# A change to a kernel

A Trainium2 kernel in raw Bass. Each change is traced through the code before it is run; then its result is given, and at the end why.

## The inputs

The reference program's inputs, by name, type and shape:

~~~text
x: float32 [32, 32, 512]
cond_128: float32 [32, 128]
fside_S_0: float32 [32]
L0_cond_weight: float32 [32, 8, 9]
L0_cond_c_weight: float32 [32, 128]
L0_ffn_gate_w: float32 [512, 8]
L0_ffn_up_w: float32 [512, 1024]
L0_ffn_down_w: float32 [1024, 512]
L0_ffn_fc1_w: float32 [512, 256]
L0_ffn_fc2_w: float32 [256, 512]
L0_ffn_expert_w: float32 [256, 256]
L0_ffn_ln_gamma: float32 [512]
L0_ffn_ln_beta: float32 [512]
L1_cond_W0: float32 [128, 128]
L1_cond_b0: float32 [128]
L1_cond_W1: float32 [128, 128]
L1_cond_b1: float32 [128]
L1_cond_W2: float32 [128, 8]
L1_cond_b2: float32 [8]
L1_cond_weight: float32 [8, 32, 32, 1]
L1_cond_bias_k: float32 [8, 32]
L1_ffn_W: float32 [512, 512]
L1_ffn_b: float32 [512]
L1_ffn_Wq: float32 [256, 512]
L1_ffn_Wk: float32 [256, 512]
L1_ffn_A: float32 [8, 16, 512]
L1_ffn_Bm: float32 [8, 512, 16]
~~~

## The kernel

This version passes the check below. Parts that the changes do not touch are left out, as marked.

~~~python
import math
from contextlib import ExitStack
import concourse.bass as bass
from concourse import mybir
F32 = mybir.dt.float32
F32R = mybir.dt.float32r
ALU = mybir.AluOpType
ACT = mybir.ActivationFunctionType
AX_X = mybir.AxisListType.X
P = 128
BANK = 512
def bass_adaln_ffn(
    nc: bass.Bass,
    x: bass.AP,
    cond_128: bass.AP,
    fside_S_0: bass.AP,
    L0_cond_weight: bass.AP,
    L0_cond_c_weight: bass.AP,
    L0_ffn_gate_w: bass.AP,
    L0_ffn_up_w: bass.AP,
    L0_ffn_down_w: bass.AP,
    L0_ffn_fc1_w: bass.AP,
# ... lines 23 to 41 left out
):
    N, C, L = x.shape
    CD = cond_128.shape[1]
    INT = L0_ffn_up_w.shape[1]
    LAT = L0_ffn_fc1_w.shape[1]
    NE = L0_ffn_gate_w.shape[1]
    KT = L0_cond_weight.shape[2]
    CG = L0_cond_weight.shape[1]
    KE, CHID = L1_cond_W2.shape[1], L1_cond_W0.shape[1]
    E, R, _ = L1_ffn_A.shape
    DK = L1_ffn_Wq.shape[0] // E
    EPS = 1e-5
    SPT = P // C
    TILES = N // SPT
    HALVES = 2
    TPH = TILES // HALVES
    NPH = N // HALVES
    TOKH = TPH * P
    PH = L // P
    IC = INT // P
    LC = LAT // P
    G = C // CG
    QW = E * DK
    HH = E * R // 2
    EH = E // 2
    QKW = QW + HH
    NWIN = 3
    XW = P + 2
    NR = 3
    SCALE = 1.0 / math.sqrt(DK)
    assert L == BANK and TOKH == BANK and PH == 4 and C == 32 and KT == 9 and 2 * QKW == 640
    xt_dram = x.rearrange("(t s) c l -> (s c) t l", s=SPT)
    out_dram = out.rearrange("(t s) c l -> (s c) t l", s=SPT)
    ctx_rows = nc.dram_tensor("ctx_rows", [N // 2, C], F32, kind="Internal").ap()
    mix_rows = nc.dram_tensor("mix_rows", [N, C], F32, kind="Internal").ap()
    sum_rows = nc.dram_tensor("sum_rows", [HALVES, P, TPH], F32, kind="Internal").ap()
    with ExitStack() as ctx:
        def sb(name, shape, dt=F32, scope=ctx):
            return scope.enter_context(nc.sbuf_tensor(name, shape, dt))
        def sem(name):
            return ctx.enter_context(nc.semaphore(name))
        PS = ctx.enter_context(nc.psum_tensor("PS", [P, 8, BANK], F32))
        D = [PS[:, b, :] for b in range(4)]
        U = [PS[:, 4, :], PS[:, 5, :]]
        M = [PS[:, 6, :], PS[:, 7, :]]
        QK = [(U[0], U[1]), (M[0], M[1])]
        ident = sb("ident", [P, P])
        ones_r = sb("ones_r", [P, P], F32R)
        ones = sb("ones", [P, P])
        X = sb("X", [P, TILES, L])
        XS = sb("XS", [P, NPH, XW])
        wconv = sb("wconv", [P, NWIN, P])
        up_hi = sb("up_hi", [P, IC, PH, P], F32R)
        up_lo = sb("up_lo", [P, IC, PH, P], F32R)
        dn_hi = sb("dn_hi", [P, IC, L], F32R)
        dn_lo = sb("dn_lo", [P, IC, L], F32R)
        fc_hi = sb("fc_hi", [P, PH, LAT], F32R)
        fc_lo = sb("fc_lo", [P, PH, LAT], F32R)
        ex_hi = sb("ex_hi", [P, LC, L], F32R)
# ... lines 101 to 108 left out
        BD = sb("BD", [P, TILES, P])
# ... lines 110 to 128 left out
        cT = sb("cT", [CD, 4, N])
# ... lines 130 to 135 left out
            def se(name, shape):
                return sb(name, shape, F32, early)
# ... lines 138 to 157 left out
            fc2 = sb("fc2", [P, LC, L], F32, raw)
# ... lines 159 to 180 left out
        fc2_hi, fc2_lo = dn_lo[:, 4:6, :], dn_lo[:, 6:8, :]
# ... lines 182 to 204 left out
        s_cT = sem("s_cT")
        s_turn2 = sem("s_turn2")
        s_ctxp = sem("s_ctxp")
# ... lines 208 to 217 left out
        s_wcT = sem("s_wcT")
        s_wconv = sem("s_wconv")
# ... lines 220 to 224 left out
        s_fc2h = sem("s_fc2h")
        s_fc2 = sem("s_fc2")
# ... lines 227 to 253 left out
        xs_v = sem("xs_v")
        xs_a = sem("xs_a")
# ... lines 256 to 310 left out
        NG = 2 * PH + 2
        def wg_src(g):
            if g < PH:
                return qk_raw[:, g]
            if g < 2 * PH:
                return w_raw[:, g - PH]
            return a_raw.rearrange("p c (a q) -> p c a q", a=2) if g == 2 * PH else b_raw
        def wg_dst(g, hi):
            if g < PH:
                return (qkT_hi if hi else qkT_lo)[:, g, :, 0:QW]
            if g < 2 * PH:
                return (wT_hi if hi else wT_lo)[:, g - PH]
            if g == 2 * PH:
                return (qkT_hi if hi else qkT_lo)[:, :, :, QW:QKW]
            return (bT_hi if hi else bT_lo)[:]
        def wg_turned(g):
            flat = fc_raw[:].rearrange("p a b -> p (a b)") if g < G0 else qk_raw[:].rearrange("p c a q -> p (c a q)")
            n = (fc_raw.shape[1] * fc_raw.shape[2] if g < G0 else PH * L) // L
            v = flat[:, g % n * L:(g % n + 1) * L]
            if g < PH:
                return v.rearrange("p (a q) -> p a q", a=2)
            return v.rearrange("p (c a q) -> p c a q", c=PH, a=2) if g == 2 * PH else v
        def groups_after(h, c):
            if h == 0:
                return [c - PH] if c >= PH else []
            return {4: [G0], 5: [G0 + 1, G0 + 2], 6: [G0 + 3, G0 + 4], 7: [G0 + 5]}.get(c, [])
        def conv_bank(T):
            return ((U[0], U[1], D[2], D[3]), (U[0], U[1], M[0], M[1]))[T // TPH][T % TPH]
        def mix_bank(T):
            return (M[T] if T < 2 else D[T % TPH]).rearrange("p (c t) -> p c t", c=PH)
        def last_half(i):
            return (D[(TILES - 1) % TPH], D[0])[i][:, i * L // 2:(i + 1) * L // 2]
        def bcast_mid(ap, n):
            return ap.unsqueeze(1).broadcast_to([ap.shape[0], n, *ap.shape[1:]])
        def down_done(eng, i):
            h, c = divmod(i, IC)
            if c == IC - 1:
                eng.wait_ge(s_ffn, TPH * (h + 1))
            else:
                eng.wait_ge(s_down, h * (IC - 1) + c + 1)
        XPARTS = [(0, 1), (1, 2), (2, TPH), (TPH, TILES)]
        XV = [10, 10, 10, 10]
        def xs_ready(T, s):
            if T < 2:
                return {0: [(xs_v, 2 * T + 1)], 2: [(xs_v, 2 * T + 2), (xs_a, T + 1)]}.get(s, [])
            if T == 2:
                return [[(xs_v, 5)], [(xs_v, 6)], [(xs_v, 7), (xs_a, 3)], [(xs_a, 4)]][s]
            return [(xs_v, 8), (xs_a, 5)] if T == TPH and s == 0 else []
        def phase_copy(eng, s, j, t0, t1):
            src = X[C * s:C * (s + 1), t0:t1, :].rearrange("p t (m j) -> p t m j", j=PH)[:, :, :, j]
            a, b = t0 % TPH, (t1 - 1) % TPH + 1
            dst = XS[C * j:C * (j + 1), a * SPT:b * SPT, 1:1 + P]\
                .rearrange("p (t s) m -> p t s m", s=SPT)[:, :, s]
            if eng is nc.vector:
                return nc.vector.tensor_copy(dst, src)
            return nc.scalar.activation(dst, src, ACT.Copy)
        @block.sync
        def _(sp):
            def load_x(i):
                t0, t1 = XPARTS[i]
                sp.dma_start(X[:, t0:t1, :], xt_dram[:, t0:t1, :]).then_inc(ld_x[i], 16)
# ... lines 372 to 376 left out
            sp.dma_start(fsb[:], fside_S_0.partition_broadcast(2 * N)).then_inc(ld_fs, 16)
            sp.dma_start(fc2[:], L0_ffn_fc2_w.rearrange("(c p) l -> p c l", p=P)).then_inc(ld_fc2, 16)
            sp.dma_start(gate[:], L0_ffn_gate_w.rearrange("(m p) e -> m p e", p=PH)).then_inc(ld_gate, 16)
            upv = L0_ffn_up_w.rearrange("(m p) i -> m p i", p=PH)
# ... lines 381 to 391 left out
            sp.dma_start(ctx_rows, rows[N // 2:N]).then_inc(s_ctxw, 16)
            sp.wait_ge(s_fc2, 1)
            for dst, src in ((W0, L1_cond_W0), (W1, L1_cond_W1), (W2, L1_cond_W2), (bk[:], L1_cond_bias_k)):
                sp.dma_start(dst, src).then_inc(ld_cond, 16)
# ... lines 396 to 404 left out
            def load_blocks(dst, w, sem_):
                wv = w.rearrange("(j c) (p a r) -> a p c j r", c=C, p=PH, r=C)
                for a in range(PH):
                    for p in range(PH):
                        sp.dma_start(dst[C * a:C * (a + 1), p].rearrange("c (j r) -> c j r", r=C), wv[a, p])\
                            .then_inc(sem_, 16)
# ... lines 411 to 428 left out
            for T in range(TILES):
                sp.wait_ge(s_fin, T + 1)
                ls = slice(0, L if T < TILES - 1 else L // 2)
                sp.dma_start(out_dram[:, T, ls], X[:, T, ls]).then_inc(s_out, 16)
            sp.wait_ge(s_out, 16 * (TILES + 1))
        @block.gpsimd
        def _(pool):
            nc.gpsimd.memset(ident[:], 0.0).then_inc(s_ident, 1)
            nc.gpsimd.memset(wc_pad[:], 0.0).then_inc(s_zero, 1)
            pool.wait_ge(s_ident, 1)
            nc.gpsimd.affine_select(out=ident[:], in_=ident[:], compare_op=ALU.not_equal, fill=1.0, base=0,
                                    pattern=[[-1, P]], channel_multiplier=1).then_inc(s_ident, 1)
            nc.gpsimd.memset(gmask[:], 1.0).then_inc(s_gmask, 1)
            pool.wait_ge(s_gmask, 1)
            nc.gpsimd.affine_select(out=gmask[:], in_=gmask[:], compare_op=ALU.is_ge, fill=0.0, base=0,
                                    pattern=[[-CG, G]], channel_multiplier=1).then_inc(s_gmask, 1)
            pool.wait_ge(s_gmask, 2)
            nc.gpsimd.affine_select(out=gmask[:], in_=gmask[:], compare_op=ALU.is_ge, fill=0.0, base=CG - 1,
                                    pattern=[[CG, G]], channel_multiplier=-1).then_inc(s_gmask, 1)
            nc.gpsimd.memset(XS[:, :, 0:1], 0.0)
            nc.gpsimd.memset(XS[:, :, XW - 1:XW], 0.0).then_inc(s_zero, 1)
            nc.gpsimd.memset(turn2[:], 0.0).then_inc(s_turn2, 1)
            pool.wait_ge(s_turn2, 1)
            nc.gpsimd.affine_select(out=turn2[:], in_=turn2[:], compare_op=ALU.not_equal, fill=1.0, base=0,
                                    pattern=[[-1, N]], channel_multiplier=1).then_inc(s_turn2, 1)
            pool.wait_ge(s_turn2, 2)
            nc.gpsimd.affine_select(out=turn2[:], in_=turn2[:], compare_op=ALU.not_equal, fill=1.0, base=-N,
                                    pattern=[[-1, N]], channel_multiplier=1).then_inc(s_turn2, 1)
            nc.gpsimd.memset(nhalf[:], -0.5).then_inc(s_foldz, 1)
            pool.wait_ge(xs_v, 7)
            pool.wait_ge(s_foldz, 1)
            nc.gpsimd.memset(fold128[2 * N:P].bitcast(mybir.dt.uint32), 0).then_inc(s_foldz, 1)
            pool.wait_ge(s_foldz, 2)
            nc.gpsimd.memset(gate_hl[:].bitcast(mybir.dt.uint32), 0).then_inc(s_gatez, 1)
            nc.gpsimd.memset(tflat[0:96], 0.0).then_inc(s_wkz, 1)
            pool.wait_ge(s_fc2h, 1)
            nc.gpsimd.tensor_tensor(fc2_lo, fc2[:], fc2_hi.bitcast(F32), ALU.subtract).then_inc(s_fc2, 1)
            pool.wait_ge(s_fc2, 1)
            nc.gpsimd.memset(cond[0:N, 384:384 + 96], 0.0).then_inc(s_att3, 1)
            nc.gpsimd.memset(BD[:], 0.0).then_inc(s_zero, 1)
            pool.wait_ge(s_fch, 1)
            nc.gpsimd.tensor_tensor(fc_lo[:], fc_raw[:], fc_hi[:].bitcast(F32), ALU.subtract).then_inc(s_fc, 1)
            def split_dn(c):
                pool.wait_ge(s_dnh, c + 1)
                nc.gpsimd.tensor_tensor(dn_lo[:, c, :], dn_raw[:, c, :], dn_hi[:, c, :].bitcast(F32),
                                        ALU.subtract).then_inc(s_dn, 1)
            split_dn(0)
            def add_beta(T):
                if T == 0:
                    pool.wait_ge(ld_gb, 32)
                if T % TPH == 0:
                    pool.wait_ge(xs_v, 7 + T // TPH)
                    pool.wait_ge(xs_a, 4 + T // TPH)
                nc.gpsimd.tensor_tensor(X[:, T, :], X[:, T, :], rowb[:], ALU.add).then_inc(s_xb, 1)
            def norm_scale(T):
                t = T % TPH
                pool.wait_ge(s_mv, T + 1)
                if T >= TPH:
                    pool.wait_ge(s_x1, T - TPH + 1)
                nc.gpsimd.tensor_scalar(ve[:, t:t + 1], mv[:, t, 1:2], EPS, 1.0, ALU.add, ALU.mult)\
                    .then_inc(s_ve, 1)
                pool.wait_ge(s_ve, T + 1)
                nc.gpsimd.tensor_tensor(rstd[:, t:t + 1], ve[:, t:t + 1], nhalf[:], ALU.pow).then_inc(s_rstd, 1)
            def add_bias(h):
                for t in range(TPH):
                    T = h * TPH + t
                    pool.wait_ge(s_yp, T + 1)
                    nc.gpsimd.tensor_tensor(X[:, T, :], X[:, T, :], rowb[:], ALU.add).then_inc(s_x1b, 1)
            def group_split(g):
                pool.wait_ge(s_wgh, g + 1)
                nc.gpsimd.tensor_tensor(wg_dst(g, False), wg_turned(g), wg_dst(g, True).bitcast(F32), ALU.subtract)\
                    .then_inc(s_wg, 1)
            for c in range(1, IC):
# ... lines 502 to 506 left out
            for T in range(TPH):
                norm_scale(T)
            pool.wait_ge(s_zero, 3)
            pool.wait_ge(s_agg, 2)
            for s in range(SPT):
                if s:
                    pool.wait_ge(s_BD, s)
                nc.gpsimd.tensor_copy(BD[C * s:C * (s + 1), :, C * s:C * (s + 1)],
                                      agg.rearrange("p o (t s) -> p s t o", s=SPT)[:, s]).then_inc(s_BD, 1)
            pool.wait_ge(s_BD, SPT)
            for T in range(TPH, TILES):
                add_beta(T)
            for g in range(G0, NG):
                group_split(g)
            for T in range(TPH, TILES):
                norm_scale(T)
            pool.wait_ge(ld_b, 16)
            add_bias(0)
            add_bias(1)
        @block.scalar
        def _(act):
            act.dma_start(wc_nat[:], L0_cond_weight).then_inc(ld_wc, 16)
            act.dma_start(cc_nat[N:N + C], L0_cond_c_weight).then_inc(ld_c, 16)
            act.wait_ge(s_ones, 1)
            nc.scalar.activation(ones_r[:], ones[:], ACT.Copy).then_inc(s_ones, 1)
            def shift_copies(i):
                act.wait_ge(ld_x[i], 16)
                for q in range(XV[i], SPT * PH):
                    s, j = divmod(q, PH)
                    last = phase_copy(nc.scalar, s, j, *XPARTS[i])
                    if i == 0 and q == 13:
                        act.wait_ge(s_wcT, 1)
                        nc.scalar.activation(wconv[:].rearrange("p a q -> p (a q)"), M[1][:, 0:NWIN * P], ACT.Copy)\
                            .then_inc(s_wconv, 1)
                    if i == 2 and q == 11:
                        last.then_inc(xs_a, 1)
                last.then_inc(xs_a, 1)
            def split_up(c):
                act.wait_ge(ld_up[c // (IC // 2)], 16)
                nc.scalar.activation(up_hi[:, c], up_raw[:, :, c * P:(c + 1) * P], ACT.Copy).then_inc(s_uph, 1)
            def split_dn(c):
                act.wait_ge(ld_dn[c // (IC // 2)], 16)
                nc.scalar.activation(dn_hi[:, c, :], dn_raw[:, c, :], ACT.Copy).then_inc(s_dnh, 1)
            def split_H(T):
                t = T % TPH
                hs = slice(t * P, (t + 1) * P)
                if T < TPH:
                    act.wait_ge(s_conv, T + 1)
                    nc.scalar.activation(H_hi[:, :, hs].rearrange("m p (n o) -> m p n o", o=C),
                                         conv_bank(T).rearrange("m (n p o) -> m p n o", n=SPT, p=PH),
                                         ACT.Copy).then_inc(s_Hh, 1)
                    return
                act.wait_ge(s_tf, T - TPH + 1)
                nc.scalar.activation(H_hi[:, :, hs], tf[:, T % 2], ACT.Copy).then_inc(s_Hh, 1)
            def up_relu(i):
                act.wait_ge(s_upp, i + 1)
                if i == 0:
                    act.wait_ge(s_ctxw, 16)
                if i:
                    act.wait_ge(s_sq, i)
                nc.scalar.activation(relu[:], U[i % 2], ACT.Relu).then_inc(s_relu, 1)
            def up_split(i):
                act.wait_ge(s_sq, i + 1)
                if i >= NR:
                    down_done(act, i - NR)
                nc.scalar.activation(R_hi[i % NR], U[i % 2], ACT.Copy).then_inc(s_Rh, 1)
            def store_sums(h):
                act.wait_ge(s_sum, h + 1)
                act.dma_start(sum_rows[h], ssum[:]).then_inc(s_sumw, 16)
            def spread_sums(h):
                act.wait_ge(s_sumw, 16 * (h + 1))
                if h:
                    act.wait_ge(s_lats, LC)
                act.dma_start(sbc[:], sum_rows[h].rearrange("p t -> (p t)").partition_broadcast(P)).then_inc(s_sb, 16)
            def gate_copy(h):
                act.wait_ge(s_gT, h + 1)
                if h:
                    act.wait_ge(s_gp, h)
                else:
                    act.wait_ge(s_fc2, 1)
                nc.scalar.activation(glog, M[0][0:2 * NE, :], ACT.Copy).then_inc(s_gTs, 1)
            def lat_split(n):
                act.wait_ge(s_lats, n + 1)
                nc.scalar.activation(lat_hi[:, n % LC], M[(n + 1) % LC], ACT.Copy).then_inc(s_lath, 1)
            def group_split(g):
                act.wait_ge(s_wgt, g + 1)
                nc.scalar.activation(wg_dst(g, True), wg_turned(g), ACT.Copy).then_inc(s_wgh, 1)
            for i in range(3):
                shift_copies(i)
            act.wait_ge(ld_fc2, 16)
            nc.scalar.activation(fc2_hi, fc2[:], ACT.Copy).then_inc(s_fc2h, 1)
            act.wait_ge(s_exTp, 1)
            nc.scalar.activation(exT_hi.rearrange("p c m -> p (c m)"), D[1], ACT.Copy).then_inc(s_exTh, 1)
            split_H(0)
            split_up(0)
            split_H(1)
            split_H(2)
            split_H(3)
            split_up(1)
            act.wait_ge(ld_gate, 16)
            act.wait_ge(s_gatez, 1)
            nc.scalar.activation(gate_hl[:, :, 0:NE], gate[:], ACT.Copy).then_inc(s_gateh, 1)
            split_up(2)
            for i in range(LC):
                act.wait_ge(s_E2p, i + 1)
                nc.scalar.activation(ex_hi[:, i, :], D[i], ACT.Copy).then_inc(s_E2h, 1)
            act.wait_ge(ld_fc, 16)
            nc.scalar.activation(fc_hi[:], fc_raw[:], ACT.Copy).then_inc(s_fch, 1)
            split_up(3)
            split_up(4)
            def hidden(i):
                act.wait_ge((s_c1p, s_c2p)[i], 1)
                nc.scalar.activation((h1, h2)[i], M[0][:, 0:N], ACT.Gelu, bias=(b0, b1)[i])\
                    .then_inc((s_c1, s_c2)[i], 1)
            def exp_att():
                act.wait_ge(s_att, 3)
                nc.scalar.activation(att[:, 2, :], att[:, 1, :], ACT.Exp, accum_out=att[:, 3, 0:1]).then_inc(s_aexp, 1)
            def split_wk():
                act.wait_ge(ld_wk, 48)
                act.wait_ge(s_down, 3)
                nc.scalar.activation(wk3, wk, ACT.Copy).then_inc(s_wkh, 1)
            def copy_attT():
                act.wait_ge(s_aTp, 1)
                nc.scalar.activation(attT3[:], M[0][0:96, 0:N], ACT.Copy).then_inc(s_aT, 1)
                nc.scalar.activation(attT2[:], M[0][0:KE, 0:N], ACT.Copy).then_inc(s_aT, 1)
            for h in range(HALVES):
                i0 = h * IC
# ... lines 634 to 676 left out
            def y_split(T):
                t = T % TPH
                act.wait_ge(s_yb, T + 1)
                nc.scalar.activation(H_hi[:, :, t * P:(t + 1) * P],
                                     mix_bank(T), ACT.Copy).then_inc(s_Yh, 1)
            def q_copy(T):
                act.wait_ge(s_qkp, T + 1)
                if T:
                    act.wait_ge(s_pr, T)
                nc.scalar.activation(qs[:], QK[T % 2][0][:, 0:QW], ACT.Copy).then_inc(s_q, 1)
            def exp_scores(T):
                act.wait_ge(s_nmx, T + 1)
                nc.scalar.activation(sm[:, T % 2, 2, :], sm[:, T % 2, 0, :], ACT.Exp, scale=SCALE,
                                     bias=sm[:, T % 2, 1, 1:2], accum_out=sm[:, T % 2, 3, 0:1]).then_inc(s_e, 1)
            def hw_split(T):
                act.wait_ge(s_hwp, T + 1)
                if T >= 2:
                    act.wait_ge(s_res, T - 1)
                nc.scalar.activation(hwT_hi[:, T % 2], QK[T % 2][0][:, 0:P], ACT.Copy).then_inc(s_hwh, 1)
            y_split(0)
            y_split(1)
# ... lines 698 to 714 left out
            exp_scores(d)
            hw_split(c)
            hw_split(d)
            act.wait_ge(s_fin, TILES + 1)
            act.dma_start(out_dram[:, d, L // 2:L], X[:, d, L // 2:L]).then_inc(s_out, 16)
        @block.vector
        def _(dve):
            def shift_copies(i):
                dve.wait_ge(ld_x[i], 16)
                for q in range(XV[i]):
                    s, j = divmod(q, PH)
                    last = phase_copy(nc.vector, s, j, *XPARTS[i])
                    if (i < 2 and q == 7) or (i == 2 and q in (3, 7)):
                        last.then_inc(xs_v, 1)
                last.then_inc(xs_v, 1)
            def split_up(c):
                dve.wait_ge(s_uph, c + 1)
                nc.vector.tensor_tensor(up_lo[:, c], up_raw[:, :, c * P:(c + 1) * P], up_hi[:, c].bitcast(F32),
                                        ALU.subtract).then_inc(s_up, 1)
            def add_ctx(T):
                dve.wait_ge(s_conv, T + 1)
                if T == TPH:
                    dve.wait_ge(s_B0, 16)
                if T >= TPH + 2:
                    dve.wait_ge(s_H, T - 1)
                nc.vector.tensor_tensor(
                    tf[:, T % 2].rearrange("m p (n o) -> m n p o", o=C),
                    conv_bank(T).rearrange("m (n p o) -> m n p o", n=SPT, p=PH),
                    B0[:, (T - TPH) * P:(T - TPH + 1) * P].rearrange("m (n o) -> m n o", o=C).unsqueeze(2)
                    .broadcast_to([P, SPT, PH, C]), ALU.add).then_inc(s_tf, 1)
            def split_H(T):
                t = T % TPH
                dve.wait_ge(s_Hh, T + 1)
                hs = slice(t * P, (t + 1) * P)
                if T < TPH:
                    nc.vector.tensor_tensor(H_lo[:, :, hs].rearrange("m p (n o) -> m p n o", o=C),
                                            conv_bank(T).rearrange("m (n p o) -> m p n o", n=SPT, p=PH),
                                            H_hi[:, :, hs].bitcast(F32).rearrange("m p (n o) -> m p n o", o=C),
                                            ALU.subtract).then_inc(s_H, 1)
                    return
                nc.vector.tensor_tensor(H_lo[:, :, hs], tf[:, T % 2], H_hi[:, :, hs].bitcast(F32),
                                        ALU.subtract).then_inc(s_H, 1)
            def gate_sum(h):
                dve.wait_ge(s_gp, h + 1)
# ... lines 759 to 769 left out
            def up_square(i):
                dve.wait_ge(s_relu, i + 1)
                nc.vector.tensor_tensor(U[i % 2], U[i % 2], relu[:], ALU.mult).then_inc(s_sq, 1)
            def up_split(i):
                dve.wait_ge(s_Rh, i + 1)
                nc.vector.tensor_tensor(R_lo[i % NR], U[i % 2], R_hi[i % NR].bitcast(F32),
                                        ALU.subtract).then_inc(s_R, 1)
            def lat_scale(n):
                dve.wait_ge(s_latp, n + 1)
                dve.wait_ge(s_sb, 16 * (n // LC + 1))
                b = M[(n + 1) % LC].rearrange("m (t q) -> m t q", t=TPH)
                nc.vector.tensor_tensor(b, b, sbc[:].rearrange("m (q t) -> m t q", t=TPH), ALU.mult).then_inc(s_lats, 1)
            def lat_split(n):
                dve.wait_ge(s_lath, n + 1)
                nc.vector.tensor_tensor(lat_lo[:, n % LC], M[(n + 1) % LC], lat_hi[:, n % LC].bitcast(F32),
                                        ALU.subtract).then_inc(s_lat, 1)
            def turn_group(g):
                if g == 0:
# ... lines 788 to 790 left out
                elif g == G0:
                    dve.wait_ge(ld_w, 16 * PH * PH)
                    dve.wait_ge(s_BD, SPT)
                    dve.wait_ge(s_dn, IC)
                elif g == 2 * PH:
# ... lines 796 to 801 left out
            def norm_stats(T):
                dve.wait_ge(s_ffn, T + 1)
                nc.vector.bn_stats(st6[:, T % 2], D[T % TPH]).then_inc(s_bn, 1)
                dve.wait_ge(s_bn, T + 1)
                if T >= TPH:
                    dve.wait_ge(s_ve, T - TPH + 1)
                nc.vector.bn_aggr(mv[:, T % TPH], st6[:, T % 2]).then_inc(s_mv, 1)
                dve.wait_ge(s_mv, T + 1)
                if T == 0:
                    dve.wait_ge(ld_gb, 32)
                nc.vector.scalar_tensor_tensor(D[T % TPH], D[T % TPH], mv[:, T % TPH, 0:1], gamma[:],
                                               ALU.subtract, ALU.mult).then_inc(s_cen, 1)
            def norm_apply(T):
                dve.wait_ge(s_rstd, T + 1)
                dve.wait_ge(s_cen, T + 1)
                dve.wait_ge(s_xb, T + 1)
                nc.vector.scalar_tensor_tensor(X[:, T, :], D[T % TPH], rstd[:, T % TPH:T % TPH + 1], X[:, T, :],
                                               ALU.mult, ALU.add).then_inc(s_x1, 1)
            nc.vector.memset(ones[:], 1.0).then_inc(s_ones, 1)
            dve.wait_ge(ld_wc, 16)
            dve.wait_ge(s_zero, 1)
            dve.wait_ge(s_gmask, 3)
            nc.vector.tensor_tensor(
                wc_pad[0:C, PH - 1:PH - 1 + KT, :].rearrange("p k (g i) -> p k g i", g=G),
                wc_nat[:].rearrange("p i k -> p k i").unsqueeze(2).broadcast_to([C, KT, G, CG]),
                gmask[:].unsqueeze(1).unsqueeze(3).broadcast_to([C, KT, G, CG]), ALU.mult).then_inc(s_wcp, 1)
            shift_copies(0)
            dve.wait_ge(s_cTp, 1)
            nc.vector.tensor_copy(cT[:], bcast_mid(M[0][:, 0:N], 4))
            nc.vector.tensor_copy(cwT[:], M[0][:, N:N + C]).then_inc(s_cT, 1)
            shift_copies(1)
            shift_copies(2)
            dve.wait_ge(ld_fs, 16)
            dve.wait_ge(s_ctxp, 1)
            nc.vector.tensor_tensor(rows[:], M[0][0:2 * N, 64:64 + C], fsb[:], ALU.add).then_inc(s_ctx, 1)
            dve.wait_ge(s_ctx, 1)
            nc.vector.tensor_copy(rows_hl[:], rows[:]).then_inc(s_ctx, 1)
            dve.wait_ge(s_ctx, 2)
            nc.vector.tensor_tensor(rows_hl[N:2 * N], rows[N:2 * N], rows_hl[N:2 * N].bitcast(F32),
                                    ALU.subtract).then_inc(s_ctx, 1)
            dve.wait_ge(s_ctx, 3)
            dve.wait_ge(s_turn2, 3)
            nc.vector.tensor_tensor(fold, bcast_mid(rows_hl[:].bitcast(F32), N // 2),
                                    turn2[:, 0:N // 2].unsqueeze(2).broadcast_to([2 * N, N // 2, C]), ALU.mult)\
                .then_inc(s_rows, 1)
            dve.wait_ge(s_exTh, 1)
            nc.vector.tensor_tensor(exT_lo.rearrange("p c m -> p (c m)"), D[1],
                                    exT_hi.rearrange("p c m -> p (c m)").bitcast(F32), ALU.subtract).then_inc(s_exT, 1)
            split_H(0)
            split_up(0)
            split_H(1)
            split_H(2)
            split_H(3)
            split_up(1)
            dve.wait_ge(s_gateh, 1)
            nc.vector.tensor_tensor(gate_hl[:, :, NE:2 * NE], gate[:], gate_hl[:, :, 0:NE].bitcast(F32),
                                    ALU.subtract).then_inc(s_gate, 1)
            split_up(2)
            def split_E2():
                dve.wait_ge(s_E2p, LC)
                for i in range(LC):
                    dve.wait_ge(s_E2h, i + 1)
                    nc.vector.tensor_tensor(ex_lo[:, i, :], D[i], ex_hi[:, i, :].bitcast(F32),
                                            ALU.subtract).then_inc(s_E2, 1)
            def att_scores():
                dve.wait_ge(s_lgp, 1)
                nc.vector.tensor_tensor(att[:, 0, :], M[0][0:N, 0:KE], b2, ALU.add).then_inc(s_att, 1)
                dve.wait_ge(s_att, 1)
                nc.vector.reduce_max(att[:, 3, 1:2], att[:, 0, :], AX_X).then_inc(s_att, 1)
                dve.wait_ge(s_att, 2)
                nc.vector.tensor_scalar(att[:, 1, :], att[:, 0, :], att[:, 3, 1:2], None, ALU.subtract)\
                    .then_inc(s_att, 1)
            def att_weights():
                dve.wait_ge(s_aexp, 1)
                nc.vector.reciprocal(att[:, 3, 2:3], att[:, 3, 0:1]).then_inc(s_att, 1)
                dve.wait_ge(s_att, 4)
                dve.wait_ge(s_att3, 1)
                nc.vector.tensor_scalar(att3[:, :, 0:KE], bcast_mid(att[:, 2, :], 3), att[:, 3, 2:3], None, ALU.mult)\
                    .then_inc(s_att, 1)
            def split_wk():
                dve.wait_ge(s_wkh, 1)
                nc.vector.tensor_tensor(wk3[32:64], wk[32:64], wk3[32:64].bitcast(F32), ALU.subtract).then_inc(s_wk, 1)
            def split_attT():
                dve.wait_ge(s_aT, 1)
                nc.vector.tensor_tensor(attT3[64:96], M[0][64:96, 0:N], attT3[64:96].bitcast(F32),
                                        ALU.subtract).then_inc(s_aTl, 1)
            def copy_aggb():
                dve.wait_ge(s_aggbp, 1)
                nc.vector.tensor_copy(aggb[:], U[1][0:N, 0:C]).then_inc(s_aggb, 1)
            def turn_agg():
                dve.wait_ge(s_AGp, 1)
                for b in range(2):
                    nc.vector.transpose(agg[:, b * (C // 2):(b + 1) * (C // 2), :].rearrange("i o n -> i (o n)"),
                                        M[b][0:C, :]).then_inc(s_agg, 1)
# ... lines 896 to 948 left out
            def y_bias(T):
                dve.wait_ge(s_yp, T + 1)
                if T == 0:
                    dve.wait_ge(s_B1, 16)
                b = mix_bank(T)
                nc.vector.tensor_tensor(b, b, bcast_mid(B1[:, T * P:(T + 1) * P], PH), ALU.add).then_inc(s_yb, 1)
            def y_split(T):
                hs = slice(T % TPH * P, (T % TPH + 1) * P)
                dve.wait_ge(s_Yh, T + 1)
                nc.vector.tensor_tensor(H_lo[:, :, hs], mix_bank(T), H_hi[:, :, hs].bitcast(F32),
                                        ALU.subtract).then_inc(s_Y, 1)
            def scores(T):
                s = sm[:, T % 2]
                dve.wait_ge(s_q, T + 1)
                nc.vector.tensor_tensor(pr[:], QK[T % 2][1][:, 0:QW], qs[:], ALU.mult).then_inc(s_pr, 1)
                dve.wait_ge(s_pr, T + 1)
                nc.vector.reduce_sum(s[:, 0, :], pr[:].rearrange("p (e d) -> p e d", e=E), AX_X).then_inc(s_sc, 1)
                dve.wait_ge(s_sc, T + 1)
                nc.vector.reduce_max(s[:, 1, 0:1], s[:, 0, :], AX_X).then_inc(s_mx, 1)
                dve.wait_ge(s_mx, T + 1)
                nc.vector.tensor_scalar(s[:, 1, 1:2], s[:, 1, 0:1], -SCALE, None, ALU.mult).then_inc(s_nmx, 1)
# ... lines 970 to 982 left out
            def hw_split(T):
                dve.wait_ge(s_hwh, T + 1)
                nc.vector.tensor_tensor(hwT_lo[:, T % 2], QK[T % 2][0][:, 0:P], hwT_hi[:, T % 2].bitcast(F32),
                                        ALU.subtract).then_inc(s_hwT, 1)
            def finish(T):
                dve.wait_ge(s_res, T + 1)
                dve.wait_ge(s_x1b, T + 1)
                nc.vector.tensor_tensor(X[:, T, :], D[T % TPH], X[:, T, :], ALU.add).then_inc(s_fin, 1)
            def finish_halves(T):
                dve.wait_ge(s_x1b, T + 1)
                for i in range(2):
                    dve.wait_ge(s_res, T + 1 + i)
                    ls = slice(i * L // 2, (i + 1) * L // 2)
                    nc.vector.tensor_tensor(X[:, T, ls], last_half(i), X[:, T, ls], ALU.add).then_inc(s_fin, 1)
# ... lines 997 to 1032 left out
            hw_split(c)
            weigh(d)
            finish(b)
            finish(c)
            hw_split(d)
            finish_halves(d)
        @block.tensor
        def _(pe):
            def mm3(o, lh, ll, rh, rl, start, stop):
                nc.tensor.matmul(o, lh, rh, start=start, stop=False)
                nc.tensor.matmul(o, lh, rl, start=False, stop=False)
                return nc.tensor.matmul(o, ll, rh, start=False, stop=stop)
            def conv(T):
                if T == TPH:
                    pe.wait_ge(s_R, IC)
                if T == TPH + 1:
                    pe.wait_ge(s_aggb, 1)
                if T == TPH + 2:
                    pe.wait_ge(s_lat, LC)
                    pe.wait_ge(s_agg, 2)
                for s in range(SPT):
                    for sem_, n in xs_ready(T, s):
                        pe.wait_ge(sem_, n)
                    for a in range(NWIN):
                        last = nc.tensor.matmul(conv_bank(T)[:, s * P:(s + 1) * P],
                                                XS[:, T % TPH * SPT + s, a:a + P], wconv[:, a],
                                                start=(a == 0 and (T >= TPH or s == 0)),
                                                stop=(T >= TPH and a == NWIN - 1))
                if T >= TPH:
                    last.then_inc(s_conv, 1)
            def conv_bias(T):
                if T == 0:
                    pe.wait_ge(s_ones, 2)
                    pe.wait_ge(s_rows, 1)
                    pe.wait_ge(s_foldz, 2)
                nc.tensor.matmul(conv_bank(T).rearrange("m (n p o) -> m n p o", n=SPT, p=PH), ones_r[:],
                                 fold128[:, T * SPT:(T + 1) * SPT, :].unsqueeze(2).broadcast_to([P, SPT, PH, C]),
                                 start=False, stop=True).then_inc(s_conv, 1)
            def gate_rows(h):
                if h == 0:
                    pe.wait_ge(s_gate, 1)
                else:
                    pe.wait_ge(s_tf, 3)
                for p in range(PH):
                    nc.tensor.matmul(M[0], gate_hl[:, p], H_hi[:, p], start=(p == 0), stop=False)
                    last = nc.tensor.matmul(M[0], gate_hl[:, p], H_lo[:, p], start=False, stop=(p == PH - 1))
                last.then_inc(s_gT, 1)
            def gate_logits(h):
                pe.wait_ge(s_gTs, h + 1)
                if h:
                    pe.wait_ge(s_tf, TPH)
                for t in range(TPH):
                    last = nc.tensor.transpose(M[1][:, t * 2 * NE:(t + 1) * 2 * NE],
                                               glog[:, t * P:(t + 1) * P], ident[0:2 * NE, 0:2 * NE])
                last.then_inc(s_gp, 1)
# ... lines 1088 to 1101 left out
            def latent(n):
                h, c = divmod(n, LC)
                if c == 0:
                    pe.wait_ge(s_logit, h + 1)
                else:
                    pe.wait_ge(s_gTs, h + 1)
                if h == 0:
                    pe.wait_ge(s_fc, 1)
                for p in range(PH):
                    last = mm3(M[(n + 1) % LC], fc_hi[:, p, c * P:(c + 1) * P], fc_lo[:, p, c * P:(c + 1) * P],
                               H_hi[:, p], H_lo[:, p], p == 0, p == PH - 1)
                last.then_inc(s_latp, 1)
# ... lines 1114 to 1130 left out
            def routed(h):
                pe.wait_ge(s_lat, LC * (h + 1))
                for t in range(TPH):
                    ts = slice(t * P, (t + 1) * P)
                    for c in range(LC):
                        mm3(D[t], lat_hi[:, c, ts], lat_lo[:, c, ts], ex_hi[:, c], ex_lo[:, c], False, False)
            def mix(T):
                if T == 0:
                    pe.wait_ge(s_BD, SPT)
                pe.wait_ge(s_x1, T + 1)
                if T < 2:
# ... lines 1142 to 1150 left out
            def qk(T):
                ts = slice(T % TPH * P, (T % TPH + 1) * P)
                pe.wait_ge(s_Y, T + 1)
                if T == 0:
                    pe.wait_ge(s_wg, NG)
                if T >= 2:
                    pe.wait_ge(s_hwT, T - 1)
                for a in range(2):
                    for p in range(PH):
                        last = mm3(QK[T % 2][a][:, 0:QKW], H_hi[:, p, ts], H_lo[:, p, ts],
                                   qkT_hi[:, p, a], qkT_lo[:, p, a], p == 0, p == PH - 1)
                last.then_inc(s_qkp, 1)
            def dense(T, parts=range(PH)):
                ts = slice(T % TPH * P, (T % TPH + 1) * P)
                if T < 2:
                    pe.wait_ge(s_x1, TPH + T + 1)
                for p in parts:
                    mm3(D[T % TPH], H_hi[:, p, ts], H_lo[:, p, ts], wT_hi[:, p], wT_lo[:, p], p == 0, False)
            def turn_hw(T):
                pe.wait_ge(s_hw, T + 1)
                nc.tensor.transpose(QK[T % 2][0][:, 0:P], hw[:], ident[:]).then_inc(s_hwp, 1)
            def combine(T):
                pe.wait_ge(s_hwT, T + 1)
                mm3(D[T % TPH], hwT_hi[:, T % 2], hwT_lo[:, T % 2], bT_hi[:], bT_lo[:], False, True)\
                    .then_inc(s_res, 1)
            def dense_half(T, i):
                ts = slice(T % TPH * P, (T % TPH + 1) * P)
                ls = slice(i * L // 2, (i + 1) * L // 2)
                if i:
                    pe.wait_ge(s_fin, TILES - TPH + 1)
                for p in range(PH):
                    mm3(last_half(i), H_hi[:, p, ts], H_lo[:, p, ts], wT_hi[:, p, ls], wT_lo[:, p, ls], p == 0, False)
            def combine_half(T, i):
                ls = slice(i * L // 2, (i + 1) * L // 2)
                pe.wait_ge(s_hwT, T + 1)
                mm3(last_half(i), hwT_hi[:, T % 2], hwT_lo[:, T % 2], bT_hi[:, ls], bT_lo[:, ls], False, True)\
                    .then_inc(s_res, 1)
            def turn_expert():
                pe.wait_ge(ld_ex, 16)
                for mc in range(LC):
                    for lc in range(LC):
                        last = nc.tensor.transpose(D[1][:, mc * LAT + lc * P:mc * LAT + (lc + 1) * P],
                                                   exraw[:, lc, mc * P:(mc + 1) * P], ident[:])
                last.then_inc(s_exTp, 1)
            def warm(n, w=P):
                for _ in range(n):
                    nc.tensor.matmul(D[0][:, 0:w], ones[:], ones[:, 0:w], start=True, stop=True)
            pe.wait_ge(s_ones, 1)
            warm(7)
            pe.wait_ge(s_ident, 2)
            pe.wait_ge(s_wcp, 1)
            for a in range(NWIN):
                for p in range(PH):
                    k0 = PH - 1 + PH * a - p
                    o0 = a * P + p * C
                    last = nc.tensor.transpose(M[1][:, o0:o0 + 2 * C],
                                               wc_pad[:, k0:k0 + PH, :].rearrange("p k c -> p (k c)"),
                                               ident[0:2 * C, 0:2 * C])
            last.then_inc(s_wcT, 1)
            pe.wait_ge(ld_c, 32)
            nc.tensor.transpose(M[0][:, 0:2 * N], cc_nat[:], ident[0:2 * N, 0:2 * N]).then_inc(s_cTp, 1)
            warm(1)
            warm(1, P // 2)
            pe.wait_ge(s_wconv, 1)
            pe.wait_ge(s_zero, 2)
            conv(0)
            pe.wait_ge(s_cT, 1)
            nc.tensor.matmul(M[0][:, 64:64 + C], cT[:].rearrange("d a n -> d (a n)"), cwT[:],
                             start=True, stop=True).then_inc(s_ctxp, 1)
            conv(1)
            turn_expert()
            conv(2)
            conv(3)
            for t in range(TPH):
                conv_bias(t)
            pe.wait_ge(s_exT, 1)
            pe.wait_ge(s_fc2, 1)
            for lc in range(LC):
                for mc in range(LC):
                    ms = slice(lc * P, (lc + 1) * P)
                    last = mm3(D[lc], exT_hi[:, mc, ms], exT_lo[:, mc, ms], fc2_hi[:, mc], fc2_lo[:, mc],
                               mc == 0, mc == LC - 1)
                last.then_inc(s_E2p, 1)
            def turn_att():
                pe.wait_ge(s_att, 5)
                nc.tensor.transpose(M[0][0:96, 0:N], att3[:].rearrange("n b k -> n (b k)"), ident[0:N, 0:N])\
                    .then_inc(s_aTp, 1)
            def mixing():
                pe.wait_ge(s_aT, 2)
                pe.wait_ge(s_aTl, 1)
                pe.wait_ge(s_R, IC)
                nc.tensor.matmul(U[1][0:N, 0:C], attT2[:], bk[:],
                                 start=True, stop=True).then_inc(s_aggbp, 1)
                pe.wait_ge(s_wk, 1)
                wf = wk3.rearrange("k o i -> k (o i)")
                for b in range(2):
                    last = nc.tensor.matmul(M[b][0:N, :], attT3[:], wf[:, b * BANK:(b + 1) * BANK],
                                            start=True, stop=True)
                last.then_inc(s_AGp, 1)
            def conditioning(c):
                if c == 2:
                    pe.wait_ge(ld_cond, 16 * 7)
                    nc.tensor.matmul(M[0][:, 0:N], W0, cT[:, 0], start=True, stop=True).then_inc(s_c1p, 1)
                elif c == 3:
                    pe.wait_ge(s_c1, 1)
                    nc.tensor.matmul(M[0][:, 0:N], W1, h1, start=True, stop=True).then_inc(s_c2p, 1)
                elif c == 4:
                    pe.wait_ge(s_c2, 1)
                    nc.tensor.matmul(M[0][0:N, 0:KE], h2, W2, start=True, stop=True).then_inc(s_lgp, 1)
                elif c == 5:
                    turn_att()
# ... lines 1262 to 1316 left out
_INS = ['x', 'cond_128', 'fside_S_0', 'L0_cond_weight', 'L0_cond_c_weight', 'L0_ffn_gate_w', 'L0_ffn_up_w',
# ... lines 1318 to 1320 left out
_OUTS = [((32, 32, 512), 'float32')]
def kernel(**inputs):
# ... lines 1323 to 1328 left out
    for name in _INS:
        a = _np.ascontiguousarray(inputs[name])
        arrays[f"in_{name}_dram"] = a
        args.append(nc.dram_tensor(f"in_{name}_dram", a.shape, _mybir.dt.from_np(a.dtype), kind="ExternalInput").ap())
    for i, (shape, dtype) in enumerate(_OUTS):
        dt = _mybir.dt.from_np(_np.dtype(dtype))
        args.append(nc.dram_tensor(f"out_{i}_dram", shape, dt, kind="ExternalOutput").ap())
# ... lines 1336 to 1340 left out
~~~

## The check

Each version is built for the chip and then run in the instruction-level simulator with its race detector on. The run must end, and the outputs must be finite and agree with the reference within bounds. A version can fail by a data race, a semaphore race, a deadlock, NaN or inf, wrong values, a read of memory that it has not written, or a refusal by the build. The simulator fills memory that was never written with NaN and refuses most reads of bytes that still belong to an earlier tile.

## Change 1, to the kernel above

~~~diff
--- before.py
+++ after.py
@@ -351,11 +351,10 @@
         XPARTS = [(0, 1), (1, 2), (2, TPH), (TPH, TILES)]
         XV = [10, 10, 10, 10]
         def xs_ready(T, s):
-            if T < 2:
-                return {0: [(xs_v, 2 * T + 1)], 2: [(xs_v, 2 * T + 2), (xs_a, T + 1)]}.get(s, [])
-            if T == 2:
-                return [[(xs_v, 5)], [(xs_v, 6)], [(xs_v, 7), (xs_a, 3)], [(xs_a, 4)]][s]
-            return [(xs_v, 8), (xs_a, 5)] if T == TPH and s == 0 else []
+            if T < 3:
+                v, a = 3 * T, 2 * T
+                return [[(xs_v, v + 1)], [(xs_v, v + 2)], [(xs_v, v + 3), (xs_a, a + 1)], [(xs_a, a + 2)]][s]
+            return [(xs_v, 10), (xs_a, 7)] if T == TPH and s == 0 else []
         def phase_copy(eng, s, j, t0, t1):
             src = X[C * s:C * (s + 1), t0:t1, :].rearrange("p t (m j) -> p t m j", j=PH)[:, :, :, j]
             a, b = t0 % TPH, (t1 - 1) % TPH + 1
@@ -455,7 +454,7 @@
             nc.gpsimd.affine_select(out=turn2[:], in_=turn2[:], compare_op=ALU.not_equal, fill=1.0, base=-N,
                                     pattern=[[-1, N]], channel_multiplier=1).then_inc(s_turn2, 1)
             nc.gpsimd.memset(nhalf[:], -0.5).then_inc(s_foldz, 1)
-            pool.wait_ge(xs_v, 7)
+            pool.wait_ge(xs_v, 9)
             pool.wait_ge(s_foldz, 1)
             nc.gpsimd.memset(fold128[2 * N:P].bitcast(mybir.dt.uint32), 0).then_inc(s_foldz, 1)
             pool.wait_ge(s_foldz, 2)
@@ -477,8 +476,8 @@
                 if T == 0:
                     pool.wait_ge(ld_gb, 32)
                 if T % TPH == 0:
-                    pool.wait_ge(xs_v, 7 + T // TPH)
-                    pool.wait_ge(xs_a, 4 + T // TPH)
+                    pool.wait_ge(xs_v, 9 + T // TPH)
+                    pool.wait_ge(xs_a, 6 + T // TPH)
                 nc.gpsimd.tensor_tensor(X[:, T, :], X[:, T, :], rowb[:], ALU.add).then_inc(s_xb, 1)
             def norm_scale(T):
                 t = T % TPH
@@ -534,12 +533,12 @@
                 for q in range(XV[i], SPT * PH):
                     s, j = divmod(q, PH)
                     last = phase_copy(nc.scalar, s, j, *XPARTS[i])
-                    if i == 0 and q == 13:
-                        act.wait_ge(s_wcT, 1)
-                        nc.scalar.activation(wconv[:].rearrange("p a q -> p (a q)"), M[1][:, 0:NWIN * P], ACT.Copy)\
-                            .then_inc(s_wconv, 1)
-                    if i == 2 and q == 11:
+                    if i < 3 and q == 11:
                         last.then_inc(xs_a, 1)
+                    if i == 0 and q == 11:
+                        for a in range(NWIN):
+                            act.wait_ge(s_wcT, a + 1)
+                            nc.scalar.activation(wconv[:, a], M[1][:, a * P:(a + 1) * P], ACT.Copy).then_inc(s_wconv, 1)
                 last.then_inc(xs_a, 1)
             def split_up(c):
                 act.wait_ge(ld_up[c // (IC // 2)], 16)
@@ -597,12 +596,12 @@
             nc.scalar.activation(fc2_hi, fc2[:], ACT.Copy).then_inc(s_fc2h, 1)
             act.wait_ge(s_exTp, 1)
             nc.scalar.activation(exT_hi.rearrange("p c m -> p (c m)"), D[1], ACT.Copy).then_inc(s_exTh, 1)
+            split_up(0)
+            split_up(1)
             split_H(0)
-            split_up(0)
             split_H(1)
             split_H(2)
             split_H(3)
-            split_up(1)
             act.wait_ge(ld_gate, 16)
             act.wait_ge(s_gatez, 1)
             nc.scalar.activation(gate_hl[:, :, 0:NE], gate[:], ACT.Copy).then_inc(s_gateh, 1)
@@ -724,7 +723,7 @@
                 for q in range(XV[i]):
                     s, j = divmod(q, PH)
                     last = phase_copy(nc.vector, s, j, *XPARTS[i])
-                    if (i < 2 and q == 7) or (i == 2 and q in (3, 7)):
+                    if i < 3 and q in (3, 7):
                         last.then_inc(xs_v, 1)
                 last.then_inc(xs_v, 1)
             def split_up(c):
@@ -825,12 +824,11 @@
                 wc_pad[0:C, PH - 1:PH - 1 + KT, :].rearrange("p k (g i) -> p k g i", g=G),
                 wc_nat[:].rearrange("p i k -> p k i").unsqueeze(2).broadcast_to([C, KT, G, CG]),
                 gmask[:].unsqueeze(1).unsqueeze(3).broadcast_to([C, KT, G, CG]), ALU.mult).then_inc(s_wcp, 1)
-            shift_copies(0)
+            for i in range(3):
+                shift_copies(i)
             dve.wait_ge(s_cTp, 1)
             nc.vector.tensor_copy(cT[:], bcast_mid(M[0][:, 0:N], 4))
             nc.vector.tensor_copy(cwT[:], M[0][:, N:N + C]).then_inc(s_cT, 1)
-            shift_copies(1)
-            shift_copies(2)
             dve.wait_ge(ld_fs, 16)
             dve.wait_ge(s_ctxp, 1)
             nc.vector.tensor_tensor(rows[:], M[0][0:2 * N, 64:64 + C], fsb[:], ALU.add).then_inc(s_ctx, 1)
@@ -847,12 +845,12 @@
             dve.wait_ge(s_exTh, 1)
             nc.vector.tensor_tensor(exT_lo.rearrange("p c m -> p (c m)"), D[1],
                                     exT_hi.rearrange("p c m -> p (c m)").bitcast(F32), ALU.subtract).then_inc(s_exT, 1)
+            split_up(0)
+            split_up(1)
             split_H(0)
-            split_up(0)
             split_H(1)
             split_H(2)
             split_H(3)
-            split_up(1)
             dve.wait_ge(s_gateh, 1)
             nc.vector.tensor_tensor(gate_hl[:, :, NE:2 * NE], gate[:], gate_hl[:, :, 0:NE].bitcast(F32),
                                     ALU.subtract).then_inc(s_gate, 1)
@@ -1042,7 +1040,7 @@
                 nc.tensor.matmul(o, lh, rh, start=start, stop=False)
                 nc.tensor.matmul(o, lh, rl, start=False, stop=False)
                 return nc.tensor.matmul(o, ll, rh, start=False, stop=stop)
-            def conv(T):
+            def conv(T, samples=range(SPT)):
                 if T == TPH:
                     pe.wait_ge(s_R, IC)
                 if T == TPH + 1:
@@ -1050,10 +1048,12 @@
                 if T == TPH + 2:
                     pe.wait_ge(s_lat, LC)
                     pe.wait_ge(s_agg, 2)
-                for s in range(SPT):
+                for s in samples:
                     for sem_, n in xs_ready(T, s):
                         pe.wait_ge(sem_, n)
                     for a in range(NWIN):
+                        if T == 0 and s == 0:
+                            pe.wait_ge(s_wconv, a + 1)
                         last = nc.tensor.matmul(conv_bank(T)[:, s * P:(s + 1) * P],
                                                 XS[:, T % TPH * SPT + s, a:a + P], wconv[:, a],
                                                 start=(a == 0 and (T >= TPH or s == 0)),
@@ -1206,21 +1206,20 @@
                     last = nc.tensor.transpose(M[1][:, o0:o0 + 2 * C],
                                                wc_pad[:, k0:k0 + PH, :].rearrange("p k c -> p (k c)"),
                                                ident[0:2 * C, 0:2 * C])
-            last.then_inc(s_wcT, 1)
+                last.then_inc(s_wcT, 1)
             pe.wait_ge(ld_c, 32)
             nc.tensor.transpose(M[0][:, 0:2 * N], cc_nat[:], ident[0:2 * N, 0:2 * N]).then_inc(s_cTp, 1)
-            warm(1)
-            warm(1, P // 2)
-            pe.wait_ge(s_wconv, 1)
             pe.wait_ge(s_zero, 2)
             conv(0)
-            pe.wait_ge(s_cT, 1)
-            nc.tensor.matmul(M[0][:, 64:64 + C], cT[:].rearrange("d a n -> d (a n)"), cwT[:],
-                             start=True, stop=True).then_inc(s_ctxp, 1)
             conv(1)
             turn_expert()
-            conv(2)
-            conv(3)
+            for s in range(SPT):
+                conv(2, [s])
+                conv(3, [s])
+                if s == 1:
+                    pe.wait_ge(s_cT, 1)
+                    nc.tensor.matmul(M[0][:, 64:64 + C], cT[:].rearrange("d a n -> d (a n)"), cwT[:],
+                                     start=True, stop=True).then_inc(s_ctxp, 1)
             for t in range(TPH):
                 conv_bias(t)
             pe.wait_ge(s_exT, 1)
~~~

### Trace

1. Hunks, in order.
 - `xs_ready`: new counts for `xs_v`/`xs_a`; T=0..2 get per-sample waits.
 - Pool: the wait before the `fold128` memset goes from `xs_v` 7 to 9.
 - `add_beta`: waits become 9/6 and 10/7.
 - ACT `shift_copies`: `xs_a` at q=11 for i<3. The single `wconv` copy from `M[1]` (bank 7) becomes three, each after `s_wcT` a+1.
 - ACT and DVE: `split_up(0)` and `split_up(1)` move ahead of `split_H(0)`.
 - DVE `shift_copies`: `xs_v` at q=3 and 7 for i<3. All three calls precede the `cT`/`cwT` copies from `M[0]`.
 - PE: `conv` takes a sample list and waits on `s_wconv` a+1. `s_wcT` is incremented per window. The two `warm` calls go. conv(2) and conv(3) interleave, and the context matmul sits after s=1.

2. Do the new shift counts match? On DVE, q runs 0..9 and increments at q=3, q=7 and after q=9, which is 3 per part and 9 after i=2. Part 3 adds only the final increment, giving 10. On ACT, q runs 10..15 and increments at q=11 and q=15, which is 2 per part and 6 after i=2, then 7. Sample 0 is q=0..3, sample 1 is q=4..7, sample 2 is q=8,9 on DVE with q=10,11 on ACT, and sample 3 is q=12..15 on ACT.

3. For T=1, v=3 and a=2, so the waits are `xs_v` 4, `xs_v` 5, then `xs_v` 6 with `xs_a` 3, then `xs_a` 4. Each names the right producer. For T=2 they are 7, 8, 9/5 and `xs_a` 6. For T=4 they are 10/7. The Pool waits of 9/6 and 10/7 agree. The final increment lands on a new `last` (q=9 or q=15), so no instruction carries two. Closed.

4. Does conv(3), whose `xs_ready` is empty, read XS too early? Part 2 spans t=2..3, so one `phase_copy` fills both tiles. For each s, `conv(2, [s])` has already waited on the same PE queue before `conv(3, [s])`. The borders are covered by `pe.wait_ge(s_zero, 2)`. Closed.

5. Does the interleave disturb accumulation? conv(2) writes D[2] (bank 2) and conv(3) writes D[3] (bank 3). `start` is true only at s=0, a=0 for each. The PSUM rule clears `has_written` in one bank only, so the other group is untouched. Later samples hit clear bits and overwrite, then accumulate within their own columns, and `conv_bias` adds with start=False. Closed.

6. Can the moved cT copy deadlock? DVE finishes parts 0..2, then waits `s_cTp`. PE increments it after the transposes and `ld_c`, before conv(0). PE waits for `s_cT` only after s=1 of conv(2)/conv(3), by which point it has needed `xs_v` 8, and DVE reaches 9 without any PE product. DVE then waits for `s_ctxp`, which PE issues once `s_cT` is 1. ACT stops at q=11 of part 0 for `s_wcT` 3, and PE's transposes need `s_wcp`, which DVE signals before its shift copies. PE conv(0) waits for `s_wconv` 1..3, and its sample 2 needs `xs_a` 1, incremented before those waits. There is no cycle.

7. Is bank 6 (`M[0]`) still ordered? The cc transpose writes it, DVE reads it after `s_cTp`, and the context matmul writes it only after `s_cT`. DVE reads `rows` after `s_ctxp`, and `gate_rows(0)` needs `s_gate`, later on DVE. `turn_expert` writes D[1], bank 1. Closed.

8. Moved `split_up`: ACT waits `ld_up[0]` and writes `up_hi[:, 0]` and `up_hi[:, 1]`; DVE waits `s_uph` 1 and 2. The two orders agree, and PE gives `s_conv` without needing them. Whether `fold128` or another early view shares bytes with `up_hi` lies in omitted lines, so nothing is concluded. The exT operands were already unordered with `split_up` before E2.

9. Now bank 7. PE runs, for a=0..2, four `nc.tensor.transpose(M[1][:, o0:o0 + 2 * C], ...)`, then `last.then_inc(s_wcT, 1)`. Window 0 has o0 = 0, 32, 64, 96, and its last transpose writes columns 96..159. Window 1 has o0 = 128..224 and its last reaches 287. Window 2 starts at 256 and its last ends at 415. All are inside the 512-column bank.

10. Does ACT read the right bytes? At a=0 it reads columns 0..127 after `s_wcT` 1, when all of window 0 is done. Columns 128..159 first hold the spill of window 0's last transpose and are rewritten by window 1's p=0 before `s_wcT` 2. The read of columns 128..255 waits for 2. Window 2 is the same. The values and byte ranges are clean.

11. Is bank 7 itself safe? After `act.wait_ge(s_wcT, 1)` ACT may read `M[1][:, 0:P]` on 128 partitions. Nothing makes PE wait before the window 1 transposes: its queue goes straight from the first increment into `M[1][:, 128:192]`, also on 128 partitions. So an ACT read and a PE write in bank 7, in all four quadrants, have no order. The same holds for ACT's window 1 copy against PE's window 2 transposes. The Trainium skill's PSUM page says TensorE writes and ScalarE reads of one bank and quadrant collide even at disjoint columns, and that a guard must go by bank rather than by address.

12. Could another chain order them? Before its first wconv copy ACT waits for `s_ones`, `ld_x[0]` and `s_wcT` 1. `ld_x[0]` is a DMA count with no link to PE's windows 1 and 2. In the other direction, PE waits for ACT's `s_wconv` only in conv(0), after all twelve transposes. The earlier form incremented only after window 2, so one wait covered every write in the bank; that cover is gone. In practice ACT may arrive late, after q=10 and q=11, but that delay is no edge. The finding stands: an unordered bank conflict.

13. Are later writers of bank 7 ordered? conv(0) waits for `s_wconv` 3 before its third matmul, and every later use of `M[1]` follows on PE. Removing `warm` drops no wait and concerns only D[0].

14. Weighing: counts, bytes, accumulation and progress all close. The one fault is the split of `s_wcT` into windows sharing bank 7, met very early at the first wconv copy. A detector that goes by order and by bank would report it; one that compares only bytes, or only actual overlap in time, might let it through. The forecast is a data race between PE's transposes into `M[1]` and ACT's copy out of it.

Verdict before the run: it fails with a data race (chance of passing: 31 in 100).

### Result

The version failed with a data race.

~~~text
PsumBankConflict: PSUM bank conflict (core 0): Activation READ(PS) and the earlier PE WRITE(PS) both use PSUM bank 7, partitions 0-31, and nothing orders them: the earlier instruction is PE instruction #19 and engine Activation is only synchronized with PE instructions through #11.
Prior Instruction I-1214 :  PE Matmult out=[dt.float32@PS_set+3936:[[4096, 128], [1, 64]]] in=[dt.float32@ident_set:[[128, 64], [1, 64]], dt.float32@wc_pad_set+256:[[480, 64], [1, 128]]] start_tensor_calc=True stop_tensor_calc=True is_transpose=True tile_size=(64, 128) tile_position=(0, 0)  update:S[s_wcT]++1
Current Instruction I-341 : ACT Activation wait:S[s_wcT]>=1 out=[dt.float32@wconv_set:[[384, 128], [1, 128]]] in=[dt.float32@PS_set+3584:[[4096, 128], [1, 128]], 0, 1, 0] func=ActivationFunctionType.Copy  update:S[s_wconv]++1
~~~

## Trying a fix

Step 11 found it: PE #19, a 64-column transpose, writes bank 7 at PS+3936 (column 352, window 2), while ACT's copy at PS+3584 holds only `s_wcT` 1, PE #11. Separate banks for the windows remove the conflict and keep the per-window handover.

~~~diff
--- before.py
+++ after.py
@@ -539,5 +539,5 @@
                         for a in range(NWIN):
                             act.wait_ge(s_wcT, a + 1)
-                            nc.scalar.activation(wconv[:, a], M[1][:, a * P:(a + 1) * P], ACT.Copy).then_inc(s_wconv, 1)
+                            nc.scalar.activation(wconv[:, a], D[1 + a][:, 0:P], ACT.Copy).then_inc(s_wconv, 1)
                 last.then_inc(xs_a, 1)
             def split_up(c):
@@ -1203,6 +1203,6 @@
                 for p in range(PH):
                     k0 = PH - 1 + PH * a - p
-                    o0 = a * P + p * C
-                    last = nc.tensor.transpose(M[1][:, o0:o0 + 2 * C],
+                    o0 = p * C
+                    last = nc.tensor.transpose(D[1 + a][:, o0:o0 + 2 * C],
                                                wc_pad[:, k0:k0 + PH, :].rearrange("p k c -> p (k c)"),
                                                ident[0:2 * C, 0:2 * C])
~~~

Windows 0, 1 and 2 use banks 1, 2 and 3, and each copy waits for its own window. `turn_expert`, `conv(2)` and `conv(3)` reuse those banks only after `conv(0)` has waited for `s_wconv` 3, and `start=True` clears the convolutions' stale bits. Counts stay the same. The main risk is a hidden second fault, likely from the earlier `split_up(1)` if its destination shares bytes with an early operand through left-out lines. Chance of passing: 70 in 100.

The patched version passed the check.

The run confirms that a separate bank per window removes the conflict and that no second fault shows in the simulator; the patched version was not run on a chip. The patch cures the fault and adds no wait. Nothing of the change is given up: the three copies and the per-window counts stay. The sharing through `split_up(1)` that the forecast feared rests on left-out lines and did not show.

## Why change 1 failed

Order between two engines must hold per PSUM bank and quadrant, as the Trainium skill's PSUM page states. Before the change the only increment of `s_wcT` followed the twelfth transpose, so ACT's one wait covered every write to the bank.

A chip is exposed too: by that page, overlapping accesses even at disjoint columns raise `PSUM_COLLISION`, and reads mostly return wrong data. Whether the timing overlaps is not run.

The trace in hindsight. The forecast was right. Steps 11 and 12 decided it and hold, and step 10 rightly kept the clean byte ranges apart from the bank question. The result settles the doubt in step 14 over whether the detector goes by bank. Step 8 left possible sharing of `up_hi` with early views open, because those lines are left out. The patched version keeps the same `split_up` order and passes, so in the simulator that doubt closes as well. The trace named no second fault, and the patched version showed none.

To carry over. When one completion increment after several PE writes is split so that another engine can start on the early part, check whether the remaining writes go to the same PSUM bank and quadrants. Disjoint columns do not make them safe.
